# A change to a kernel

A Trainium2 kernel in Tile for eight cores. Each change is traced through the code before it is run; then its result is given, and at the end why.

## The inputs

From the reference program:

~~~python
kernel_name = 'mk_flamingo_gated_d1_seqx_r4_5069a5'
~~~

The reference program's inputs, by name, type and shape, before any split over the cores:

~~~text
x: bfloat16 [8, 512, 256]
ctx_1024: bfloat16 [8, 512, 256]
g_xattn: bfloat16 [1]
g_ffn: bfloat16 [1]
L0_xattn_Wq: bfloat16 [256, 256]
L0_xattn_Wkv: bfloat16 [32, 256]
L0_xattn_Wc: bfloat16 [256, 256]
L0_ffn_gate_w: bfloat16 [256, 8]
L0_ffn_w1: bfloat16 [8, 256, 1024]
L0_ffn_b1: bfloat16 [8, 1024]
L0_ffn_w2: bfloat16 [8, 1024, 256]
L0_ffn_b2: bfloat16 [8, 256]
~~~

## The kernel

This version passes the check below.

~~~python
import contextlib
import concourse.bass as bass
import concourse.tile as tile
from concourse import mybir
from concourse.libnrt import PhysicalAddress
from concourse.replica_groups import get_dma_mask_from_physical, logical_to_physical_core_id
F32 = mybir.dt.float32
BF = mybir.dt.bfloat16
U32 = mybir.dt.uint32
AF = mybir.ActivationFunctionType
OP = mybir.AluOpType
AX = mybir.AxisListType
CAP = 96
EPS = 1e-5
BANKS = {"L": 3, "S": 2, "O": 2, "V": 1}
def input_shard_spec():
    b = ("core_a", "core_b", "hbm")
    return {"x": (b, None, None), "ctx_1024": (b, None, None)}
def kernel(tc, ins, outs):
    nc = tc.nc
    out = outs[0]
    V, A, G, T, S = nc.vector, nc.scalar, nc.gpsimd, nc.tensor, nc.sync
    with (
        tc.sbuf_pool(name="cst", bufs=1) as cst,
        tc.sbuf_pool(name="wts", bufs=1) as wts,
        tc.sbuf_pool(name="act", bufs=1) as act,
        tc.sbuf_pool(name="wrk", bufs=4) as wrk,
        tc.sbuf_pool(name="lng", bufs=2) as lng,
        tc.sbuf_pool(name="min4", bufs=4) as min4,
        tc.psum_pool(name="ps", bufs=1) as ps,
        tc.manual_schedule(),
    ):
        def sb(shape, dt, name, pool=act, **k):
            return pool.tile(shape, dt, name=name, **k)
        def pt(tag, shape, dt=F32, name=None):
            return ps.tile(shape, dt, name=name or ("p" + tag), tag=tag, bufs=BANKS[tag])
        x_sb = sb([128, 4, 256], BF, "x_sb")
        c_sb = sb([128, 4, 256], BF, "c_sb")
        wq = sb([128, 2, 256], BF, "wq")
        wkv = sb([32, 256], BF, "wkv")
        wc = sb([128, 2, 256], BF, "wc")
        gw = sb([128, 2, 8], BF, "gw")
        b1r = sb([64, 128], BF, "b1r")
        b2 = sb([8, 256], BF, "b2")
        gg = sb([128, 2], BF, "gg")
        tg = sb([128, 2], F32, "tg")
        tmp1 = sb([128, 1], F32, "tmp1")
        V.memset(tmp1[:], 0.0)
        cin = ins["ctx_1024"][0].rearrange("(p t) d -> p t d", t=4)
        S.dma_start(out=wq[:], in_=ins["L0_xattn_Wq"].rearrange("(k p) d -> p k d", p=128))
        A.dma_start(out=c_sb[:, 0:2, :], in_=cin[:, 0:2, :])
        S.dma_start(out=c_sb[:, 2:4, :], in_=cin[:, 2:4, :])
        A.dma_start(out=x_sb[:], in_=ins["x"][0].rearrange("(p t) d -> p t d", t=4))
        A.activation(tmp1[:], tmp1[:], AF.Exp)
        S.dma_start(out=wkv[:], in_=ins["L0_xattn_Wkv"][:, :])
        S.dma_start(out=wc[:], in_=ins["L0_xattn_Wc"].rearrange("(k p) d -> p k d", p=128))
        S.dma_start(out=gg[:, 0:1], in_=ins["g_xattn"][None, :].to_broadcast([128, 1]))
        S.dma_start(out=gg[:, 1:2], in_=ins["g_ffn"][None, :].to_broadcast([128, 1]))
        S.dma_start(out=gw[:], in_=ins["L0_ffn_gate_w"].rearrange("(k p) e -> p k e", p=128))
        S.dma_start(out=b1r[:], in_=ins["L0_ffn_b1"].rearrange("e (f p) -> (e f) p", p=128))
        S.dma_start(out=b2[:], in_=ins["L0_ffn_b2"][:, :])
        w1s, w2s = [], []
        for e in range(8):
            w1 = sb([128, 2, 1024], BF, f"w1_{e}", wts)
            w2 = sb([128, 8, 256], BF, f"w2_{e}", wts)
            S.dma_start(out=w1[:], in_=ins["L0_ffn_w1"][e].rearrange("(k p) f -> p k f", p=128))
            S.dma_start(out=w2[:], in_=ins["L0_ffn_w2"][e].rearrange("(f p) d -> p f d", p=128))
            w1s.append(w1)
            w2s.append(w2)
        onesf = sb([128, 128], F32, "onesf", cst)
        ident = sb([128, 128], BF, "ident", cst)
        tri0 = sb([128, 128], BF, "tri0", cst)
        tri = sb([128, 128], BF, "tri", cst)
        onesb = sb([128, 128], BF, "onesb", cst)
        mean = sb([128, 128], BF, "mean", cst)
        V.memset(onesb[:], 1.0)
        V.memset(onesf[:], 1.0)
        V.memset(mean[:], 1.0 / 256)
        G.affine_select(out=ident[:], in_=onesb[:], compare_op=OP.is_equal, fill=0.0, base=0,
                        pattern=[[-1, 128]], channel_multiplier=1)
        G.affine_select(out=tri0[:], in_=onesb[:], compare_op=OP.is_gt, fill=0.0, base=0,
                        pattern=[[1, 128]], channel_multiplier=-1)
        G.affine_select(out=tri[:], in_=tri0[:], compare_op=OP.not_equal, fill=-256.0, base=0,
                        pattern=[[-1, 128]], channel_multiplier=1)
        iota = sb([128, 256], BF, "iota", cst)
        G.iota(iota[:, 0:192], pattern=[[1, 192]], base=-256, channel_multiplier=0,
               allow_small_or_imprecise_dtypes=True)
        G.iota(iota[:, 192:256], pattern=[[1, 64]], base=-128, channel_multiplier=0,
               allow_small_or_imprecise_dtypes=True)
        iota8 = sb([128, 2, 2, 8], F32, "iota8", cst)
        G.iota(iota8[:], pattern=[[0, 4], [1, 8]], base=0, channel_multiplier=0,
               allow_small_or_imprecise_dtypes=True)
        hm = sb([128, 8], F32, "hm", cst)
        hmt = sb([128, 8], F32, "hmt", cst)
        G.affine_select(out=hmt[:], in_=onesf[:, 0:8], compare_op=OP.is_ge, fill=0.0, base=0,
                        pattern=[[-16, 8]], channel_multiplier=1)
        G.affine_select(out=hm[:], in_=hmt[:], compare_op=OP.is_ge, fill=0.0, base=15,
                        pattern=[[16, 8]], channel_multiplier=-1)
        nhalf = sb([128, 4], F32, "nhalf", cst)
        G.memset(nhalf[:], -0.5)
        v1 = sb([128, 34], BF, "v1")
        G.memset(v1[:], 0.0)
        idcs = []
        for hf in range(2):
            idc = sb([128, 272], BF, f"idc{hf}")
            G.tensor_copy(idc[:, 0:128], ident[:])
            G.tensor_copy(idc[:, 144:272], ident[:])
            idcs.append(idc)
        def rstd_of(mv, n, name):
            rs = sb([128, n], F32, name + "rs")
            ve = sb([128, n], F32, name + "ve")
            G.tensor_scalar(ve[:], mv[:, :, 1], EPS, None, op0=OP.add)
            G.tensor_tensor(rs[:], ve[:], nhalf[:, 0:n], op=OP.pow)
            return rs
        def warm(tag, n):
            fill(pt(tag, [128, 512], name="warm"), n)
        def fill(bank, n):
            for i in range(n):
                T.matmul(bank[:], lhsT=onesb[:], rhs=onesb[:, None, :].to_broadcast([128, 4, 128]), start=True, stop=True)
        warm("V", 6)
        pid = nc.partition_id(engines=[mybir.EngineType.SP, mybir.EngineType.Pool])
        wqcs = [sb([128, 256], BF, f"wqc{k}") for k in range(2)]
        mvqs = [sb([128, 2], F32, f"mvq{k}") for k in range(2)]
        sts = [sb([128, 6], F32, "stq", wrk) for k in range(2)]
        for k in range(2):
            V.bn_stats(sts[k][:], wq[:, k, :])
        for k in range(2):
            V.bn_aggr(mvqs[k][:], sts[k][:])
        for k in range(2):
            V.tensor_scalar(wqcs[k][:], wq[:, k, :], mvqs[k][:, 0:1], None, op0=OP.subtract)
        def transposes(src, tag):
            ps2 = [pt(tag, [128, 512], BF, name="tr") for d in range(2)]
            for d in range(2):
                for t in range(4):
                    T.transpose(ps2[d][:, t * 128:(t + 1) * 128], src[:, t, d * 128:(d + 1) * 128], ident[:])
            return ps2
        cT_ps = transposes(c_sb, "S")
        w_ps = pt("L", [128, 2, 288], BF, name="wkvq")
        for d in range(2):
            T.transpose(w_ps[:, d, 256:288], wkv[:, d * 128:(d + 1) * 128], ident[0:32, 0:32])
        for k in range(2):
            for d in range(2):
                T.transpose(w_ps[:, d, k * 128:(k + 1) * 128], wq[:, k, d * 128:(d + 1) * 128], ident[:])
        xr_ps = transposes(x_sb, "L")
        cTs = [sb([128, 512], BF, f"cT{d}") for d in range(2)]
        wqT = sb([128, 2, 256], BF, "wqT")
        wkvT = sb([128, 2, 144], BF, "wkvT")
        gks = [sb([128, 512], BF, f"gk{m}") for m in range(2)]
        xrs = [sb([128, 512], BF, f"xr{m}") for m in range(2)]
        g_ps = [pt("O", [128, 512]) for m in range(2)]
        mvs = [sb([128, 2, 2], F32, f"mv1_{hf}") for hf in range(2)]
        def stats1(t):
            st = sb([128, 6], F32, "st1", wrk)
            V.bn_stats(st[:], x_sb[:, t, :])
            V.bn_aggr(mvs[t // 2][:, t % 2, :], st[:])
        A.copy(cTs[0][:], cT_ps[0][:])
        V.tensor_copy(cTs[1][:], cT_ps[1][:])
        for m in range(2):
            for k in range(2):
                T.matmul(g_ps[m][:], lhsT=wqcs[k][:, m * 128:(m + 1) * 128], rhs=cTs[k][:], start=(k == 0), stop=(k == 1))
        A.copy(xrs[0][:], xr_ps[0][:])
        stats1(0)
        V.tensor_copy(xrs[1][:], xr_ps[1][:])
        stats1(1)
        A.copy(gks[0][:], g_ps[0][:])
        V.tensor_copy(gks[1][:], g_ps[1][:])
        stats1(2)
        A.copy(wkvT[:, :, 0:128].rearrange("p k (r i) -> p k r i", r=8),
               w_ps[:, :, None, 256:272].to_broadcast([128, 2, 8, 16]))
        A.copy(wkvT[:, :, 128:144], w_ps[:, :, 272:288])
        A.copy(wqT[:], w_ps[:, :, 0:256])
        rss = {}
        def rstd1(hf):
            rss[hf] = rstd_of(mvs[hf], 2, f"a{hf}")
        rstd1(0)
        nmxs = [sb([128, 1], F32, f"nmx{t}") for t in range(4)]
        ssums = [sb([128, 3], F32, "ssum0"), sb([128, 1], F32, "ssum1")]
        sgns = [sb([128, 512], BF, f"sgn{t}") for t in range(4)]
        tiess = [sb([128, 3], F32, "ties0"), sb([128, 1], F32, "ties1")]
        rws = [sb([128, 3], BF, "rw0"), sb([128, 1], BF, "rw1")]
        scs = [pt("L", [128, 512], name="sc") for t in range(3)] + [pt("V", [128, 512], name="sc")]
        def score(t, k):
            T.matmul(scs[t][:], lhsT=xrs[k][:, t * 128:(t + 1) * 128], rhs=gks[k][:], start=(k == 0), stop=(k == 1))
        def sign(t):
            V.tensor_reduce(nmxs[t][:], scs[t][:], axis=AX.X, op=OP.max, negate=(t < 3))
            if t == 3:
                V.tensor_scalar(sgns[t][:], scs[t][:], nmxs[t][:], 0.0, op0=OP.is_equal, op1=OP.add, accum_out=ssums[1][:])
                return
            A.activation(sgns[t][:], scs[t][:], AF.Sign, bias=nmxs[t][:], accum_out=ssums[t // 3][:, t % 3:t % 3 + 1])
        def tie(c):
            if c == 0:
                V.tensor_scalar(tiess[c][:], ssums[c][:], 512.0, None, op0=OP.add)
            with nc.allow_low_precision("0/1 row weights"):
                V.reciprocal(rws[c][:], (tiess if c == 0 else ssums)[c][:])
        kp = sb([128, 4, 128], BF, "kp")
        vp = sb([128, 4, 16], F32, "vp")
        kv_pss = []
        def kvproj(jj):
            kv_ps = pt("S", [128, 2, 256])
            for j in range(2):
                jb = jj * 2 + j
                for k in range(2):
                    T.matmul(kv_ps[:, j, 0:144], lhsT=cTs[k][:, jb * 128:(jb + 1) * 128], rhs=wkvT[:, k, :],
                             start=(j == 0 and k == 0), stop=(j == 1 and k == 1), skip_group_check=True)
            kv_pss.append(kv_ps)
        xhs = [sb([128, 2, 256], BF, f"xh{hf}") for hf in range(2)]
        def normx(t):
            hf, c = divmod(t, 2)
            V.tensor_scalar(xhs[hf][:, c, :], x_sb[:, t, :], mvs[hf][:, c, 0:1], rss[hf][:, c:c + 1],
                            op0=OP.subtract, op1=OP.mult)
        xTs = [sb([128, 2, 256], BF, f"xT{hf}") for hf in range(2)]
        qTs = [sb([128, 2, 256], BF, f"qT{hf}") for hf in range(2)]
        xTp = {}
        def xtrans(hf):
            xTp[hf] = pt("S", [128, 2, 2, 128], BF)
            for t in range(2):
                for d in range(2):
                    T.transpose(xTp[hf][:, d, t, :], xhs[hf][:, t, d * 128:(d + 1) * 128], ident[:])
        def qproj(hf):
            q_ps = pt("S", [128, 2, 256])
            for m in range(2):
                for k in range(2):
                    T.matmul(q_ps[:, m, :], lhsT=wqT[:, k, m * 128:(m + 1) * 128], rhs=xTs[hf][:, k, :],
                             start=(m == 0 and k == 0), stop=(m == 1 and k == 1), skip_group_check=True)
            if hf == 0:
                A.copy(qTs[hf][:], q_ps[:])
            else:
                V.tensor_copy(qTs[hf][:], q_ps[:])
        wcT = sb([128, 2, 256], BF, "wcT")
        b1T = sb([128, 64], F32, "b1T")
        gwc = sb([128, 2, 8], BF, "gwc")
        htg = sb([128, 2], F32, "htg")
        for t in range(4):
            for k in range(2):
                score(t, k)
            if t == 1:
                kvproj(0)
                kvproj(1)
        for jj in range(2):
            A.copy(kp[:, jj * 2:jj * 2 + 2, :], kv_pss[jj][:, :, 0:128])
            A.copy(vp[:, jj * 2:jj * 2 + 2, :], kv_pss[jj][:, :, 128:144])
        wcT_ps = pt("O", [128, 2, 256], BF)
        for k in range(2):
            for d in range(2):
                T.transpose(wcT_ps[:, d, k * 128:(k + 1) * 128], wc[:, k, d * 128:(d + 1) * 128], ident[:])
        b1_ps = pt("O", [128, 64], BF)
        T.transpose(b1_ps[:], b1r[:], ident[0:64, 0:64])
        warm("S", 7)
        for t in range(4):
            sign(t)
        A.activation(tg[:], gg[:], AF.Tanh)
        A.activation(wcT[:], wcT_ps[:], AF.Copy, scale=tg[:, 0:1])
        A.copy(b1T[:], b1_ps[:])
        tie(1)
        tie(0)
        normx(0)
        normx(1)
        cn_ps = pt("L", [128, 4])
        def counts(t):
            rw = rws[t // 3][:, t % 3:t % 3 + 1]
            if t < 3:
                T.matmul(cn_ps[:], lhsT=onesb[:], rhs=rw.to_broadcast([128, 4]), start=(t == 0), stop=False,
                         skip_group_check=True)
            for j in range(4):
                T.matmul(cn_ps[:, j:j + 1], lhsT=sgns[t][:, j * 128:(j + 1) * 128], rhs=rw,
                         start=False, stop=(j == 3 and t == 3), skip_group_check=True)
        for t in range(4):
            counts(t)
        xtrans(0)
        cnt = sb([128, 4], F32, "cnt")
        mskf = sb([128, 4], F32, "mskf")
        mskb = sb([128, 4], BF, "mskb")
        V.tensor_scalar(mskb[:], cn_ps[:], 1e-3, None, op0=OP.is_gt)
        V.tensor_copy(xTs[0][:], xTp[0][:].rearrange("p d t c -> p d (t c)"))
        rk_ps = pt("L", [128, 4])
        T.matmul(rk_ps[:], lhsT=tri[:], rhs=mskb[:], start=True, stop=False, skip_group_check=True)
        for j in range(1, 4):
            T.matmul(rk_ps[:, j:4], lhsT=onesb[:], rhs=mskb[:, 0:4 - j], start=False, stop=(j == 3), skip_group_check=True)
        rk = sb([128, 4], F32, "rk")
        V.tensor_copy(rk[:], rk_ps[:])
        warm("V", 1)
        qproj(0)
        warm("V", 1)
        A.copy(cnt[:], cn_ps[:])
        G.tensor_copy(mskf[:], mskb[:])
        Ps = [sb([128, 256], BF, f"P{j}") for j in range(4)]
        for j in range(4):
            V.tensor_scalar(Ps[j][:], iota[:], rk[:, j:j + 1], None, op0=OP.is_equal)
        stats1(3)
        rstd1(1)
        kT_ps = pt("L", [128, 192])
        for j in range(4):
            T.matmul(kT_ps[:], lhsT=kp[:, j, :], rhs=Ps[j][:, 0:192], start=(j == 0), stop=(j == 3))
        warm("V", 3)
        kTb = sb([128, 320], BF, "kTb")
        ksts = [sb([128, 384], BF, f"kst{r}") for r in range(4)]
        def kmask(r):
            a, b = 2 * r, 2 * r + 1
            V.tensor_scalar(ksts[r][:, 0:192], kTb[:, 0:192], hm[:, a:a + 1], None, op0=OP.mult)
            V.tensor_scalar(ksts[r][:, 192:384], kTb[:, 128:320], hm[:, b:b + 1], None, op0=OP.mult)
        V.tensor_copy(kTb[:, 0:192], kT_ps[:])
        A.activation(ksts[0][:, 192:256], kTb[:, 128:192], AF.Copy, scale=hm[:, 1:2])
        V.tensor_scalar(ksts[0][:, 0:192], kTb[:, 0:192], hm[:, 0:1], None, op0=OP.mult)
        V.tensor_copy(kTb[:, 192:320], kTb[:, 0:128])
        kmask(1)
        V.tensor_scalar(ksts[0][:, 256:384], kTb[:, 0:128], hm[:, 1:2], None, op0=OP.mult)
        kmask(2)
        kmask(3)
        vx = sb([128, 4, 17], BF, "vx")
        V.tensor_tensor(vx[:, :, 0:16], vp[:], cnt[:, :, None].to_broadcast([128, 4, 16]), op=OP.mult)
        V.tensor_copy(vx[:, :, 16], cnt[:])
        v0 = sb([128, 17], BF, "v0")
        def values():
            v_ps = pt("S", [128, 2, 17])
            for s in range(2):
                for j in range(4):
                    T.matmul(v_ps[:, s, :], lhsT=Ps[j][:, s * 128:(s + 1) * 128], rhs=vx[:, j, :],
                             start=(s == 0 and j == 0), stop=(s == 1 and j == 3), skip_group_check=True)
            V.tensor_copy(v0[:], v_ps[:, 0, :])
            V.tensor_copy(v1[0:64, 0:17], v_ps[0:64, 1, :])
            V.tensor_copy(v1[64:128, 17:34], v_ps[64:128, 1, :])
        def gates():
            gm_ps = pt("S", [128, 8])
            for k in range(2):
                T.matmul(gm_ps[:], lhsT=mean[:], rhs=gw[:, k, :], start=(k == 0), stop=(k == 1))
            V.tensor_tensor(gwc[:], gw[:], gm_ps[:, None, :].to_broadcast([128, 2, 8]), op=OP.subtract)
            V.tensor_scalar(htg[:, 0:1], tg[:, 1:2], 0.5, None, op0=OP.mult)
            V.tensor_scalar(htg[:, 1:2], tg[:, 1:2], -0.5, None, op0=OP.mult)
        o_bfs = [sb([128, 2, 2, 128], BF, f"o_bf{hf}") for hf in range(2)]
        oTs = [sb([128, 2, 2, 128], BF, f"oT{hf}") for hf in range(2)]
        opvs = {}
        exs = {}
        def qk(hf, m, g, i):
            q = qTs[hf][:, m, :]
            if i == 0:
                exs[hf, m, g] = sb([128, 6, 256], BF, "ex", wrk)
            ex = exs[hf, m, g]
            lg = pt("L", [128, 2, 256])
            if i < 2:
                r = 2 * g + i
                T.matmul(lg[:, 0, :], lhsT=ksts[r][:, 128:256], rhs=q, start=True, stop=False, skip_group_check=True)
                T.matmul(lg[:, 1, :], lhsT=ksts[r][:, 0:128], rhs=q, start=False, stop=True, skip_group_check=True)
            else:
                for c in range(2):
                    T.matmul(lg[:, c, :], lhsT=ksts[2 * g + c][:, 256:384], rhs=q, start=(c == 0), stop=(c == 1),
                             skip_group_check=True)
            A.activation(ex[:, 2 * i:2 * i + 2, :], lg[:], AF.Exp, scale=0.25)
        def pv(hf, m, g):
            ex = exs[hf, m, g]
            if g == 0:
                opvs[hf, m] = pt("VO"[m], [128, 2, 8, 17], name="opv")
            opv = opvs[hf, m]
            for i in range(2):
                r = 2 * g + i
                for t in range(2):
                    tt = slice(t * 128, (t + 1) * 128)
                    dst = opv[:, t, 2 * r:2 * r + 2, :]
                    T.matmul(dst, lhsT=ex[:, 2 * i, tt], rhs=v1[:], start=(r == 0 and t == 0), stop=False,
                             skip_group_check=True)
                    T.matmul(dst[:, 0, :], lhsT=ex[:, 2 * i + 1, tt], rhs=v0[:], start=False, stop=False,
                             skip_group_check=True)
                    T.matmul(dst[:, 1, :], lhsT=ex[:, 4 + i, tt], rhs=v0[:], start=False, stop=(r == 3 and t == 1),
                             skip_group_check=True)
        def norm(hf, m):
            opv = opvs[hf, m]
            rec = sb([128, 2, 8], F32, "rec", wrk)
            V.reciprocal(rec[:], opv[:, :, :, 16])
            V.tensor_tensor(o_bfs[hf][:, m].rearrange("p t (h i) -> p t h i", h=8),
                            opv[:, :, :, 0:16], rec[:, :, :, None].to_broadcast([128, 2, 8, 16]), op=OP.mult)
        def otrans(hf, m):
            oT_ps = pt("S", [128, 2, 128], BF)
            for t in range(2):
                T.transpose(oT_ps[:, t, :], o_bfs[hf][:, m, t, :], ident[:])
            if hf == 1:
                A.copy(oTs[hf][:, m], oT_ps[:])
            else:
                V.tensor_copy(oTs[hf][:, m], oT_ps[:])
        res = {}
        accs = {}
        def outproj(hf, d):
            if d == 0:
                accs[hf] = pt("O" if hf < 2 else "V", [128, 2, 256], name=f"acc{hf}")
                for t in range(2):
                    T.matmul(accs[hf][:, t, :], lhsT=ident[:], rhs=x_sb[:, hf % 2 * 2 + t, :], start=(t == 0), stop=False,
                             skip_group_check=True)
            for t in range(2):
                T.matmul(accs[hf][:, t, :], lhsT=oTs[hf][:, d, t, :], rhs=wcT[:, d, :], start=False, stop=False,
                         skip_group_check=True)
        R = {}
        def r_copy(hf):
            R[hf] = r = {}
            r["xw"] = xw = sb([128, 2, 256], BF, f"xw{hf}")
            V.tensor_copy(xw[:], accs[hf][:])
            r["mv"] = sb([128, 2, 2], F32, f"mv{hf}")
        def r_stats(hf, t):
            st = sb([128, 6], F32, "st2", wrk)
            V.bn_stats(st[:], accs[hf][:, t, :])
            V.bn_aggr(R[hf]["mv"][:, t, :], st[:])
        def r_trans(hf):
            r = R[hf]
            r["x2T_ps"] = x2T_ps = pt("S", [128, 2, 2, 128], BF)
            for t in range(2):
                for d in range(2):
                    T.transpose(x2T_ps[:, d, t, :], r["xw"][:, t, d * 128:(d + 1) * 128], ident[:])
        def r_evac(hf):
            r = R[hf]
            r["x2T"] = x2T = sb([128, 2, 2, 128], BF, f"x2T{hf}")
            V.tensor_copy(x2T[:], r["x2T_ps"][:])
        def r_rstd(hf):
            r = R[hf]
            r["rs"] = rstd_of(r["mv"], 2, f"b{hf}")
        def r_gate(hf):
            r = R[hf]
            bank = pt("S", [128, 512])
            if hf == 0:
                fill(bank, 2)
            gl_ps = bank[:, 0:16].rearrange("p (t e) -> p t e", t=2)
            for t in range(2):
                for d in range(2):
                    T.matmul(gl_ps[:, t, :], lhsT=r["x2T"][:, d, t, :], rhs=gwc[:, d, :], start=(t == 0 and d == 0),
                             stop=(t == 1 and d == 1), skip_group_check=True)
            mx = sb([128, 2, 8], F32, f"mx{hf}")
            for t in range(2):
                V.max(mx[:, t, :], gl_ps[:, t, :])
            r["Mb"] = Mb = sb([128, 2, 8], BF, f"Mb{hf}")
            V.tensor_tensor(Mb[:], gl_ps, mx[:, :, 1:2].to_broadcast([128, 2, 8]), op=OP.is_ge)
            r["eq"] = eq = sb([128, 2, 2, 8], BF, f"eq{hf}")
            V.tensor_tensor(eq[:, :, 0], gl_ps, mx[:, :, 0:1].to_broadcast([128, 2, 8]), op=OP.is_ge)
            r["mx"] = mx
        def r_df(hf):
            r = R[hf]
            mx, eq = r["mx"], r["eq"]
            df0 = sb([128, 2], F32, f"df0{hf}")
            r["df"] = df = sb([128, 2], F32, f"df{hf}")
            V.tensor_tensor(df0[:], mx[:, :, 0], mx[:, :, 1], op=OP.subtract)
            V.tensor_tensor(eq[:, :, 1], r["Mb"][:], eq[:, :, 0], op=OP.subtract)
            V.tensor_tensor(df[:], df0[:], r["rs"][:], op=OP.mult)
        def r_gate_exact(hf):
            r = R[hf]
            gl_ps = pt("S", [128, 2, 8])
            for t in range(2):
                for d in range(2):
                    T.matmul(gl_ps[:, t, :], lhsT=r["x2T"][:, d, t, :], rhs=gwc[:, d, :], start=(t == 0 and d == 0),
                             stop=(t == 1 and d == 1), skip_group_check=True)
            gl = sb([128, 2, 8], F32, f"gl{hf}")
            V.tensor_copy(gl[:], gl_ps[:])
            mxs = [sb([128, 8], F32, f"mx{hf}{t}") for t in range(2)]
            ix = sb([128, 2, 8], U32, f"ix{hf}")
            for t in range(2):
                V.max(mxs[t][:], gl[:, t, :])
            for t in range(2):
                V.max_index(ix[:, t, :], mxs[t][:], gl[:, t, :])
            r["eq"] = eq = sb([128, 2, 2, 8], BF, f"eq{hf}")
            V.tensor_tensor(eq[:], iota8[:], ix[:, :, 0:2, None].to_broadcast([128, 2, 2, 8]), op=OP.is_equal)
            r["Mb"] = Mb = sb([128, 2, 8], BF, f"Mb{hf}")
            V.tensor_tensor(Mb[:], eq[:, :, 0], eq[:, :, 1], op=OP.add)
            df = sb([128, 2], F32, f"df{hf}")
            for t in range(2):
                V.tensor_scalar(df[:, t:t + 1], mxs[t][:, 0:1], mxs[t][:, 1:2], r["rs"][:, t:t + 1],
                                op0=OP.subtract, op1=OP.mult)
            r["df"] = df
        def r_x2(hf):
            r = R[hf]
            r["x2"] = x2 = sb([128, 2, 256], BF, f"x2{hf}")
            if hf == 0:
                nb = sb([128, 2], F32, f"nb{hf}")
                G.tensor_scalar(nb[:], r["mv"][:, :, 0], -1.0, None, op0=OP.mult)
                nr = sb([128, 2], F32, f"nr{hf}")
                G.tensor_tensor(nr[:], nb[:], r["rs"][:], op=OP.mult)
                A.activation(x2[:, 1, :], r["xw"][:, 1, :], AF.Identity, bias=nr[:, 1:2], scale=r["rs"][:, 1:2])
            for t in range(1 if hf == 0 else 2):
                V.tensor_scalar(x2[:, t, :], r["xw"][:, t, :], r["mv"][:, t, 0:1], r["rs"][:, t:t + 1],
                                op0=OP.subtract, op1=OP.mult)
        def r_pos(hf):
            r = R[hf]
            pos_ps = pt("S", [128, 2, 8])
            T.matmul(pos_ps[:], lhsT=tri[:], rhs=r["Mb"][:], start=True, stop=False, skip_group_check=True)
            T.matmul(pos_ps[:, 1, :], lhsT=onesb[:], rhs=r["Mb"][:, 0, :], start=False, stop=True, skip_group_check=True)
            pos = sb([128, 2, 8], F32, f"pos{hf}")
            V.tensor_copy(pos[:], pos_ps[:])
            res[hf] = (accs[hf], r["x2"], pos)
        def r_tanh(hf):
            r = R[hf]
            r["th"] = th = sb([128, 2], F32, f"th{hf}")
            A.activation(th[:], r["df"][:], AF.Tanh, scale=0.5)
            r["wt"] = wt = sb([128, 2, 2], F32, f"wt{hf}")
            A.activation(wt[:, :, 0], th[:], AF.Identity, bias=htg[:, 0:1], scale=htg[:, 0:1])
            A.activation(wt[:, :, 1], th[:], AF.Identity, bias=htg[:, 0:1], scale=htg[:, 1:2])
        def r_weights(hf):
            r = R[hf]
            wt = r["wt"]
            cw = sb([128, 2, 2, 8], F32, f"cw{hf}")
            V.tensor_tensor(cw[:], r["eq"][:], wt[:, :, :, None].to_broadcast([128, 2, 2, 8]), op=OP.mult)
            cb = idcs[hf][:, 128:144].rearrange("p (t e) -> p t e", t=2)
            V.tensor_tensor(cb, cw[:, :, 0], cw[:, :, 1], op=OP.add)
        def r_bias1(hf):
            cT2_ps = pt("S", [8, 2, 128], BF)
            for t in range(2):
                T.transpose(cT2_ps[:, t, :], idcs[hf][:, 128 + 8 * t:136 + 8 * t], ident[:])
            R[hf]["cT2"] = cT2 = sb([8, 2, 128], BF, f"cT2{hf}")
            V.tensor_copy(cT2[:], cT2_ps[:])
        def r_bias2(hf):
            for t in range(2):
                T.matmul(accs[hf][:, t, :], lhsT=R[hf]["cT2"][:, t, :], rhs=b2[:], start=False, stop=False,
                         skip_group_check=True)
        xes, hs, pws, ys, wss = {}, {}, {}, {}, {}
        Pes = {}
        def onehot(i):
            hf, e = divmod(i, 8)
            pos = res[hf][2]
            Pes[i] = sb([128, 2, CAP], BF, "Pe", wrk)
            for t in range(2):
                V.tensor_scalar(Pes[i][:, t, :], iota[:, 0:CAP], pos[:, t, e:e + 1], None, op0=OP.is_equal)
        def dispatch(i):
            hf, e = divmod(i, 8)
            x2 = res[hf][1]
            bank = pt("S", [128, 512])
            if i == 0:
                fill(bank, 2)
            xe_ps = bank[:, 0:2 * CAP].rearrange("p (d c) -> p d c", d=2)
            for d in range(2):
                for t in range(2):
                    T.matmul(xe_ps[:, d, :], lhsT=x2[:, t, d * 128:(d + 1) * 128], rhs=Pes[i][:, t, :],
                             start=(d == 0 and t == 0), stop=(d == 1 and t == 1), skip_group_check=True)
            xe = sb([128, 2, CAP], BF, "xe", wrk)
            V.tensor_copy(xe[:], xe_ps)
            xes[i] = xe
        def up(i, g):
            e = i % 8
            if g == 0:
                hs[i] = sb([128, 8, CAP], BF, "h", wrk)
            h = hs[i]
            bank = pt("L", [128, 512])
            if i == 0 and g == 0:
                fill(bank, 2)
            h_ps = bank[:, 0:4 * CAP].rearrange("p (f c) -> p f c", f=4)
            for f4 in range(4):
                f = g * 4 + f4
                for k in range(2):
                    T.matmul(h_ps[:, f4, :], lhsT=w1s[e][:, k, f * 128:(f + 1) * 128], rhs=xes[i][:, k, :],
                             start=(f4 == 0 and k == 0), stop=(f4 == 3 and k == 1), skip_group_check=True)
            for f4 in range(4):
                f = g * 4 + f4
                A.activation(h[:, f, :], h_ps[:, f4, :], AF.Gelu, bias=b1T[:, e * 8 + f:e * 8 + f + 1])
        def slots(i):
            hf, e = divmod(i, 8)
            idc = idcs[hf]
            pT_ps = pt("S", [CAP, 264])
            T.matmul(pT_ps[:, 0:136], lhsT=Pes[i][:, 0, :], rhs=idc[:, 0:136], start=True, stop=False, skip_group_check=True)
            T.matmul(pT_ps[:, 128:264], lhsT=Pes[i][:, 1, :], rhs=idc[:, 136:272], start=False, stop=True, skip_group_check=True)
            pw = sb([CAP, 264], BF, "pw", wrk)
            ws = sb([CAP, 1], F32, "ws", wrk)
            V.tensor_copy(pw[:], pT_ps[:])
            V.tensor_copy(ws[:], pT_ps[:, 128 + e:129 + e])
            pws[i], wss[i] = pw, ws
        def down(i):
            e = i % 8
            y_ps = pt("V", [CAP, 256])
            for f in range(8):
                T.matmul(y_ps[:], lhsT=hs[i][:, f, :], rhs=w2s[e][:, f, :], start=(f == 0), stop=(f == 7))
            y = sb([CAP, 256], BF, "y", wrk)
            V.tensor_scalar(y[:], y_ps[:], wss[i][:, 0:1], None, op0=OP.mult)
            ys[i] = y
        def combine(i):
            hf, e = divmod(i, 8)
            acc = res[hf][0]
            for t in range(2):
                T.matmul(acc[:, t, :], lhsT=pws[i][:, t * 136:t * 136 + 128], rhs=ys[i][:], start=False,
                         stop=(e == 7 and t == 1), skip_group_check=True)
        everys = [sb([128, 8, 256], BF, f"every{t}") for t in range(4)]
        out4 = out.rearrange("b (p t) d -> p b t d", t=4)
        def finish_half(hf, source):
            mines = [sb([128, 256], BF, "mine", min4) for t in range(2)]
            for t in range(2):
                V.tensor_copy(mines[t][:], source[:, t, :])
            for arm in tc.SwitchCoreId([mybir.EngineType.Pool]):
                rank = arm.logical % 8
                base = arm.logical - rank
                root = logical_to_physical_core_id(base, arm.node_id_4)
                pa = PhysicalAddress.from_phys(root, node_id=arm.node_id_4)
                masks = [get_dma_mask_from_physical(logical_to_physical_core_id(base + r, arm.node_id_4), root)
                         for r in range(8)]
                total = sum(bin(m).count("1") for m in masks)
                for t in range(2):
                    cc.remote_dma(everys[2 * hf + t][:, rank], mines[t][:], remote_sem=cc.sems[2 * hf + t], pid=pa.pnc,
                                  routing_id=pa.rid, dma_engine_mask=masks[rank])
            with tc.If(pid == 0):
                for t in (2 * hf, 2 * hf + 1):
                    cc.wait_inc(cc.sems[t], total, acquire=[everys[t][:]])
                    S.dma_start(out=out4[:, :, t, :], in_=everys[t][:])
        totals = []
        bd = sb([128, 128], BF, "bd", cst)
        thr = sb([128, 12], F32, "thr", cst)
        vios = sb([128, 2, 12], BF, "vios")
        bad = sb([1, 1], mybir.dt.int32, "bad")
        kmax = sb([128, 1], F32, "kmax")
        qms = [sb([128, 2], F32, f"qm{hf}") for hf in range(2)]
        bprs = [sb([128, 2], BF, f"bpr{hf}") for hf in range(2)]
        def check_consts():
            G.tensor_copy(bd[:].rearrange("p (h i) -> p h i", h=8), hm[:, :, None].to_broadcast([128, 8, 16]))
            G.memset(thr[:, 0:2], 240.0)
            G.memset(thr[:, 2:10], CAP + 0.5)
            G.memset(thr[:, 10:11], 192.5)
            G.memset(thr[:, 11:12], 512.5)
        def check_bound(hf):
            if hf == 0:
                V.tensor_reduce(kmax[:], kTb[:, 0:192], axis=AX.X, op=OP.max, apply_absolute_value=True)
            V.tensor_reduce(qms[hf][:], qTs[hf][:], axis=AX.X, op=OP.max, apply_absolute_value=True)
            V.tensor_scalar(bprs[hf][:], qms[hf][:], kmax[:, 0:1], None, op0=OP.mult)
        def check_half(hf):
            c_ps = pt("S", [128, 12])
            T.matmul(c_ps[:, 0:2], lhsT=bd[:], rhs=bprs[hf][:], start=True, stop=False, skip_group_check=True)
            for t in range(2):
                T.matmul(c_ps[:, 2:10], lhsT=onesb[:], rhs=R[hf]["Mb"][:, t, :], start=False, stop=False, skip_group_check=True)
            for j in range(4):
                T.matmul(c_ps[:, 10:11], lhsT=onesb[:], rhs=mskb[:, j:j + 1], start=False, stop=False, skip_group_check=True)
            for t in range(2):
                for e in range(8):
                    T.matmul(c_ps[:, 11:12], lhsT=onesb[:], rhs=R[hf]["Mb"][:, t, e:e + 1], start=False,
                             stop=(t == 1 and e == 7), skip_group_check=True)
            V.tensor_tensor(vios[:, hf, :], c_ps[:], thr[:], op=OP.is_gt)
        def check_all():
            v_ps = pt("S", [1, 24])
            T.matmul(v_ps[:], lhsT=onesb[:, 0:1], rhs=vios[:], start=True, stop=True)
            badf = sb([1, 1], F32, "badf")
            V.tensor_reduce(badf[:], v_ps[:], axis=AX.X, op=OP.max)
            V.tensor_scalar(bad[:], badf[:], 1.0, None, op0=OP.min)
        def long_way():
            kT_ps = pt("L", [128, 512])
            for k in range(2):
                T.matmul(kT_ps[:], lhsT=wkvT[:, k, 0:128], rhs=cTs[k][:], start=(k == 0), stop=(k == 1))
            k8 = sb([128, 512], BF, "k8")
            V.tensor_copy(k8[:], kT_ps[:])
            nm_ps = pt("L", [128, 512])
            for j in range(4):
                mb = sb([128, 128], BF, "mb", lng)
                V.tensor_scalar(mb[:], onesb[:], mskf[:, j:j + 1], None, op0=OP.mult)
                T.matmul(nm_ps[:, j * 128:(j + 1) * 128], lhsT=mb[:], rhs=ident[:], start=(j == 0), stop=(j == 3),
                         skip_group_check=True)
            negm = sb([128, 512], F32, "negm")
            V.tensor_scalar(negm[:], nm_ps[:], 1.0, 1e30, op0=OP.subtract, op1=OP.mult)
            for hf in range(2):
                o_bfs.append(sb([128, 2, 2, 128], BF, f"o_long{hf}"))
                oTs.append(sb([128, 2, 2, 128], BF, f"oT_long{hf}"))
                idcs.append(sb([128, 272], BF, f"idc_long{hf}"))
            for h in range(8):
                kh = sb([128, 512], BF, "kh", lng)
                V.tensor_scalar(kh[:], k8[:], hm[:, h:h + 1], None, op0=OP.mult)
                for hf in range(2):
                    for m in range(2):
                        for t in range(2):
                            lg = pt("L", [128, 512])
                            T.matmul(lg[:], lhsT=qTs[hf][:, m, t * 128:(t + 1) * 128], rhs=kh[:], start=True, stop=True)
                            lm = sb([128, 512], F32, "lm", lng)
                            V.tensor_tensor(lm[:], lg[:], negm[:], op=OP.add)
                            nmx = sb([128, 1], F32, "lnmx", lng)
                            V.tensor_reduce(nmx[:], lm[:], axis=AX.X, op=OP.max, negate=True)
                            nm4 = sb([128, 1], F32, "lnm4", lng)
                            V.tensor_scalar(nm4[:], nmx[:], 0.25, None, op0=OP.mult)
                            p = sb([128, 512], BF, "lp", lng)
                            A.activation(p[:], lm[:], AF.Exp, scale=0.25, bias=nm4[:])
                            pT_ps = pt("S", [128, 4, 128], BF)
                            for j in range(4):
                                T.transpose(pT_ps[:, j, :], p[:, j * 128:(j + 1) * 128], ident[:])
                            pT = sb([128, 4, 128], BF, "lpT", lng)
                            V.tensor_copy(pT[:], pT_ps[:])
                            po = pt("S", [128, 17])
                            for j in range(4):
                                T.matmul(po[:], lhsT=pT[:, j, :], rhs=vx[:, j, :], start=(j == 0), stop=(j == 3))
                            rec = sb([128, 1], F32, "lrec", lng)
                            V.reciprocal(rec[:], po[:, 16:17])
                            V.tensor_scalar(o_bfs[2 + hf][:, m, t, h * 16:(h + 1) * 16], po[:, 0:16], rec[:, 0:1], None,
                                            op0=OP.mult)
            for hf in (2, 3):
                for m in range(2):
                    otrans(hf, m)
                for d in range(2):
                    outproj(hf, d)
                r_copy(hf)
                for t in range(2):
                    r_stats(hf, t)
                r_trans(hf)
                r_evac(hf)
                r_rstd(hf)
                r_gate_exact(hf)
                r_x2(hf)
                r_tanh(hf)
                r_weights(hf)
                r_bias1(hf)
                r_bias2(hf)
                x2, x2T = R[hf]["x2"], sb([128, 2, 2, 128], BF, f"x2n{hf}")
                x2T_ps = pt("S", [128, 2, 2, 128], BF)
                for t in range(2):
                    for d in range(2):
                        T.transpose(x2T_ps[:, d, t, :], x2[:, t, d * 128:(d + 1) * 128], ident[:])
                V.tensor_copy(x2T[:], x2T_ps[:])
                cf = sb([128, 2, 8], F32, f"cf{hf}")
                V.tensor_copy(cf[:], idcs[hf][:, 128:144].rearrange("p (t e) -> p t e", t=2))
                total = sb([128, 2, 256], F32, f"tot{hf}")
                V.tensor_copy(total[:], accs[hf][:])
                for e in range(8):
                    h = sb([128, 8, 256], BF, "lh", lng)
                    for f in range(8):
                        h_ps = pt("L", [128, 256])
                        for k in range(2):
                            T.matmul(h_ps[:], lhsT=w1s[e][:, k, f * 128:(f + 1) * 128], rhs=x2T[:, k],
                                     start=(k == 0), stop=(k == 1))
                        A.activation(h[:, f, :], h_ps[:], AF.Gelu, bias=b1T[:, e * 8 + f:e * 8 + f + 1])
                    for t in range(2):
                        y_ps = pt("L", [128, 256])
                        for f in range(8):
                            T.matmul(y_ps[:], lhsT=h[:, f, t * 128:(t + 1) * 128], rhs=w2s[e][:, f, :],
                                     start=(f == 0), stop=(f == 7))
                        V.scalar_tensor_tensor(total[:, t, :], y_ps[:], cf[:, t, e:e + 1], total[:, t, :],
                                               op0=OP.mult, op1=OP.add)
                totals.append(total)
        lgs = iter([(hf, m, g, i) for hf in range(2) for m in range(2) for g in range(2) for i in range(3)])
        def nx(n=1):
            for _ in range(n):
                qk(*next(lgs))
        stack = contextlib.ExitStack()
        cc = stack.enter_context(tc.collective(replica_groups=[list(range(8))], shared_outs=[ev[:] for ev in everys], sems=4))
        nx(3)
        normx(2)
        values()
        nx(2)
        normx(3)
        pv(0, 0, 0)
        nx(1)
        xtrans(1)
        V.tensor_copy(xTs[1][:], xTp[1][:].rearrange("p d t c -> p d (t c)"))
        nx(1)
        pv(0, 0, 1)
        norm(0, 0)
        nx(1)
        qproj(1)
        nx(2)
        pv(0, 1, 0)
        otrans(0, 0)
        nx(1)
        outproj(0, 0)
        gates()
        check_consts()
        nx(2)
        pv(0, 1, 1)
        norm(0, 1)
        nx(2)
        otrans(0, 1)
        nx(1)
        pv(1, 0, 0)
        outproj(0, 1)
        r_copy(0)
        nx(2)
        r_trans(0)
        nx(1)
        pv(1, 0, 1)
        r_stats(0, 0)
        r_evac(0)
        r_stats(0, 1)
        r_rstd(0)
        nx(2)
        r_gate(0)
        nx(2)
        pv(1, 1, 0)
        nx(1)
        r_x2(0)
        A.activation(tmp1[:], tmp1[:], AF.Gelu)
        r_pos(0)
        onehot(0)
        r_df(0)
        r_tanh(0)
        pv(1, 1, 1)
        norm(1, 0)
        dispatch(0)
        onehot(1)
        up(0, 0)
        dispatch(1)
        norm(1, 1)
        up(0, 1)
        r_weights(0)
        otrans(1, 0)
        otrans(1, 1)
        onehot(2)
        slots(0)
        up(1, 0)
        r_bias1(0)
        outproj(1, 0)
        outproj(1, 1)
        r_copy(1)
        up(1, 1)
        r_bias2(0)
        dispatch(2)
        slots(1)
        r_stats(1, 0)
        down(0)
        onehot(3)
        r_trans(1)
        check_bound(0)
        check_bound(1)
        check_half(0)
        rest = {2: (lambda: r_stats(1, 1), lambda: (r_rstd(1), r_evac(1))),
                3: (lambda: r_gate(1), lambda: (r_x2(1), r_df(1))),
                4: (lambda: (r_tanh(1), check_half(1)), lambda: (r_pos(1), check_all())),
                5: (lambda: r_weights(1), lambda: onehot(8)),
                6: (lambda: r_bias1(1), lambda: onehot(9)),
                7: (lambda: r_bias2(1), lambda: None)}
        def items(a, b):
            for i in range(a, b):
                if i < 16:
                    up(i, 0)
                if i < 16:
                    up(i, 1)
                combine(i - 2)
                if i - 2 == 7:
                    finish_half(0, accs[0])
                if i in rest:
                    rest[i][0]()
                if i < 15:
                    dispatch(i + 1)
                if i < 16:
                    slots(i)
                if i <= 16:
                    down(i - 1)
                if i in rest:
                    rest[i][1]()
                if i < 14 and (i + 2) % 8 not in (0, 1):
                    onehot(i + 2)
        items(2, 8)
        engines = [mybir.EngineType.PE, mybir.EngineType.Activation, mybir.EngineType.DVE, mybir.EngineType.Pool,
                   mybir.EngineType.SP]
        bad_r = nc.values_load(bad[0:1, 0:1], engines=engines, min_val=0, max_val=1)
        with tc.If(bad_r == 0, preferred_fallthrough_block=True) as cond:
            items(8, 18)
            finish_half(1, accs[1])
        with cond.Else():
            long_way()
            for hf in range(2):
                finish_half(hf, totals[hf])
        stack.close()
~~~

## The check

Each version is built for the chip and then run in the instruction-level simulator with its race detector on. The run must end, and the outputs must be finite and agree with the reference within bounds. A version can fail by a data race, a semaphore race, a deadlock, NaN or inf, wrong values, a read of memory that it has not written, or a refusal by the build. The simulator fills memory that was never written with NaN and refuses most reads of bytes that still belong to an earlier tile. Tile gives a tile its slot at its first write; tiles of one tag take their slots in the order in which the code first writes them, while other ready work may be reordered; a deadlock over slots is found when the kernel is built.

## Change 1, to the kernel above

~~~diff
--- before.py
+++ after.py
@@ -338,12 +338,15 @@
             lg = pt("L", [128, 2, 256])
             if i < 2:
                 r = 2 * g + i
-                T.matmul(lg[:, 0, :], lhsT=ksts[r][:, 128:256], rhs=q, start=True, stop=False, skip_group_check=True)
-                T.matmul(lg[:, 1, :], lhsT=ksts[r][:, 0:128], rhs=q, start=False, stop=True, skip_group_check=True)
+                rr = slice(32 * r, 32 * r + 32)
+                T.matmul(lg[:, 0, :], lhsT=ksts[r][rr, 128:256], rhs=q[rr], start=True, stop=False, skip_group_check=True, tile_position=(32*r, 0))
+                T.matmul(lg[:, 1, :], lhsT=ksts[r][rr, 0:128], rhs=q[rr], start=False, stop=True, skip_group_check=True, tile_position=(32*r, 0))
             else:
                 for c in range(2):
-                    T.matmul(lg[:, c, :], lhsT=ksts[2 * g + c][:, 256:384], rhs=q, start=(c == 0), stop=(c == 1),
-                             skip_group_check=True)
+                    r = 2 * g + c
+                    rr = slice(32 * r, 32 * r + 32)
+                    T.matmul(lg[:, c, :], lhsT=ksts[r][rr, 256:384], rhs=q[rr], start=(c == 0), stop=(c == 1),
+                             skip_group_check=True, tile_position=(32*r, 0))
             A.activation(ex[:, 2 * i:2 * i + 2, :], lg[:], AF.Exp, scale=0.25)
         def pv(hf, m, g):
             ex = exs[hf, m, g]
~~~

### Trace

1. The diff, hunk by hunk (one hunk, in `qk`).
 - `i < 2` branch: `lhsT` goes from `ksts[r][:, ...]` to `ksts[r][rr, ...]`, and `rhs` from `q` to `q[rr]`, with rr = 32r..32r+31. `tile_position=(32*r, 0)` is added. The target is one `lg` bank of tag L.
 - `else` branch: the same slicing for r = 2g+c, so c=0 and c=1 have different `tile_position`. Both write one `lg` bank. Shapes, start/stop flags, the Exp read and the tags are unchanged.

2. Does dropping 96 of the 128 contraction rows alter the sums? `hmt` keeps p - 16j >= 0 and `hm` keeps 15 + 16j - p >= 0, so column j of `hm` is 1 on partitions 16j..16j+15. `kmask(r)` uses columns 2r and 2r+1. For r=0 the live rows are 0..31, for r=1 they are 32..63, and for r=3 they are 96..127. `ksts[0]` is filled by separate writes using `hm[:, 0:1]` and `hm[:, 1:2]`, with the same rows. Every dropped row was a product with zero, so the values survive.

3. Are the bytes written under these names? Columns 0:192 and 192:384 of `ksts[1..3]` come from `kmask`. `ksts[0]` gets 0:192, 192:256 and 256:384. `q[rr]` is a 32-partition part of `qTs[hf][:, m, :]`, written whole by `qproj`. The slices are narrower reads of written tiles, so memory is covered.

4. Are the operands legal? K=32, with start partitions 0, 32, 64 and 96; `lhsT` is [32, 128], `rhs` is [32, 256], and the output is [128, 256] fp32 starting at partition 0. The Trainium skill's tensor-engine page wants the tile position to match the operands' start partitions, at multiples of 32. Row 32r and column 0 match both operands and output. Each `lg` is 2 x 256 x 4 = 2048 bytes, one bank. No refusal follows from the printed lines.

5. `i < 2`, first trip (hf=0, m=0, g=0, i=0): r=0. Both matmuls sit at (0,0), the first to columns 0..255 with start, the second to columns 256..511 without. At g=1, i=1, r=3 and both sit at (96,0). One row tile writes each bank, so order within the tile is the ordinary one. Next, i=1 has r=1 but takes another of the three L slots. Could it overlap i=0? Yes, but in a different bank, which is harmless.

6. `else`, first trip (0,0,0,2), the third call of `nx(3)`: c=0 takes `ksts[0][0:32, 256:384]` at (0,0) into `lg[:, 0, :]`; c=1 takes `ksts[1][32:64, 256:384]` at (32,0) into `lg[:, 1, :]`. These are adjacent on the tensor queue, each streaming 256 columns, and both outputs cover all four quadrants of the same bank. Does anything hold the second until the first has drained? There is no dependency on data, and the columns are disjoint. The skill's tensor-engine page says matmuls on distinct row groups run concurrently, starting about 4 ns apart and completing in order; ordered completion does not separate their writes in time.

7. Could the bank tracking add the order? Tile serializes a same-bank pair of two engines. Two TensorE instructions get queue order only, with row tiles named as the exception. The skill's PSUM page states that different row tiles may not access one bank at the same time, that software must synchronise them, and that two such writes into one bank x quadrant raise a collision, at 4 or more fp32 columns as an error. Here there are 256. No wait, separate tile or intervening instruction appears between c=0 and c=1.

8. Other trips: (0,0,1,2) has r=2 and r=3, positions (64,0) and (96,0), again one bank. The last call (1,1,1,2) has the same shape. All eight i=2 calls contain the pair. `start=True` on c=0 also clears the bank's bits while c=1 can be writing.

9. Bank reuse: the Exp reads `lg` after both matmuls, and the next L tile waits for that release, so no new cross-engine hazard arises. `long_way` does not call `qk`. Semaphores and pool sizes are unchanged.

10. Weighing: values, coverage and operand placement hold. The fault met first is the i=2 pair: two row tiles writing one PSUM bank with nothing ordering them, present on every schedule. The forecast is a PSUM bank conflict; the remaining doubt is whether the simulator models row-tile overlap.

Verdict before the run: it fails with a data race (chance of passing: 21 in 100).

### Result

The version failed with a data race.

~~~text
concourse.bass_interp.WorkerRaceCondition: Worker process crashed during simulation: 1 (exit code 1), 2 (exit code 1), 3 (exit code 1), 4 (exit code 1), 5 (exit code 1), 6 (exit code 1), 7 (exit code 1), 8 (exit code 1)
Worker 1 raised bass_rust.PsumBankConflict: PSUM bank conflict (core 0): PE WRITE(pL_499) and the earlier PE WRITE(pL_499) both use PSUM bank 3, partitions 0-31, and nothing orders them: the earlier instruction is PE instruction #210 and engine PE is only synchronized with PE instructions through #194. PSUM collision: two Tensor Engine matmuls from different row tiles (stationary operands at SBUF partitions 0 and 32, tiling mode 32x128) write the same PSUM bank quadrant (partitions 0-127 and 0-127) without ordering. The PE array runs different row tiles of one tiling mode concurrently; on trn2 [cut]
Prior Instruction I-500 :  PE Matmult out=[dt.float32@pL_499_set:[[512, 128], [1, 256]]] in=[dt.bfloat16@qT0_318_set:[[512, 32], [1, 256]], dt.bfloat16@kst0_451_set+256:[[384, 32], [1, 128]]] start_tensor_calc=True stop_tensor_calc=False tile_size=(32, 128) tile_position=(0, 0) ldweights=False  layer=timed_kernel
Current Instruction I-501 :  PE Matmult out=[dt.float32@pL_499_set+256:[[512, 128], [1, 256]]] in=[dt.bfloat16@qT0_318_set+16384:[[512, 32], [1, 256]], dt.bfloat16@kst1_452_set+12544:[[384, 32], [1, 128]]] start_tensor_calc=False stop_tensor_calc=True tile_size=(32, 128) tile_position=(32, 0) ldweights=False  update:S[PE_88]+=2 layer=timed_kernel
Prior Instruction Traceback:
File "kernel.py", line 726, in kernel
nx(3)
File "kernel.py", line 723, in nx
qk(*next(lgs))
File "kernel.py", line 348, in qk
T.matmul(lg[:, c, :], lhsT=ksts[r][rr, 256:384], rhs=q[rr], start=(c == 0), stop=(c == 1),
~~~

## Trying a fix

Steps 6 and 7 found this: I-500 and I-501 are the pair for c=0 and c=1 into pL_499, bank 3, at positions (0, 0) and (32, 0). The repair needs one row tile per bank; no PSUM bank is spare, so both take the shared 64-row slice.

~~~diff
--- before.py
+++ after.py
@@ -345,7 +345,7 @@
                 for c in range(2):
                     r = 2 * g + c
-                    rr = slice(32 * r, 32 * r + 32)
+                    rr = slice(64 * g, 64 * g + 64)
                     T.matmul(lg[:, c, :], lhsT=ksts[r][rr, 256:384], rhs=q[rr], start=(c == 0), stop=(c == 1),
-                             skip_group_check=True, tile_position=(32*r, 0))
+                             skip_group_check=True, tile_position=(64 * g, 0))
             A.activation(ex[:, 2 * i:2 * i + 2, :], lg[:], AF.Exp, scale=0.25)
         def pv(hf, m, g):
~~~

Both matmuls of the pair now sit at (64 * g, 0), so one row tile writes the bank. Heads 4g to 4g+3 live in those 64 rows; the extra 32 rows of each stationary operand are written zeros, so the sums stay. No tile or bank is added. The new risk is the switch between 32-row, 64-row and full-array matmuls, but these write different banks or a bank already read by another engine. A pass is likely. Chance of passing: 88 in 100.

The patched version passed the check.

The run confirms that one row tile for the pair clears the conflict and keeps the values; nothing was run on a chip. It is a cure: both writes now share a row tile. The pair gives up its 32-row slices and its overlap across row groups; the `i < 2` calls keep theirs. "no PSUM bank is spare, so both take" overstates: the eight banks are assigned, but each matmul could use its own of the three L slots, and a wait would also serve.

## Why change 1 failed

The deciding rule is in the Trainium skill's PSUM page: different row tiles may not write one bank at the same time, and software must order them. In the passing kernel both matmuls used all 128 rows, so they were not different row tiles, and queue order was enough.

The fault is real on a chip too: the PSUM page reports the collision error, measured at four or more fp32 columns per matmul.

The trace in hindsight. The forecast was right, by the right cause. Step 6 decided it and step 7 supplied the rule.

Step 9's "the next L tile waits for that release" is wrong as worded: tag L has three slots (`"L": 3`), so the wait falls on the tile that takes the same slot again, three L allocations later. That does not touch the finding. Step 1's "Shapes" are unchanged only for the outputs: both operands shrink from 128 partitions to 32, as step 4 has it.

The result settles the doubt in step 10: the simulator does model row-tile overlap. Step 2's claim that the sums survive is borne out by the patched version for the 32-row slices of the `i < 2` calls; for the pair only a 64-row slice was run to the end.

To carry over. When matmuls are cut to row slices of the array with a tile position, check that the matmuls of one tiling mode writing one PSUM bank x quadrant use the same row tile or have a wait or an explicit drain between them, since disjoint columns and queue order do not separate them.
